# A change to a kernel

A Trainium2 kernel in Tile. Each change is traced through the code before it is run; then its result is given, and at the end why.

## The kernel

This version passes the check below.

~~~python
import math
from contextlib import ExitStack
import concourse.bass as bass
import concourse.tile as tile
from concourse import mybir
from concourse.masks import make_identity
from concourse._compat import with_exitstack
F32 = mybir.dt.float32
F32R = mybir.dt.float32r
F16 = mybir.dt.float16
BF16 = mybir.dt.bfloat16
AF = mybir.ActivationFunctionType
ALU = mybir.AluOpType
AX = mybir.AxisListType
PSUM = bass.MemoryType.PSUM
DRAM = bass.MemoryType.DRAM
P = 128
D = 512
S = 2048
DK = 256
NH = 8
DH = 32
BLK = 512
NBLK = S // BLK
NP = BLK // P
SB = 256
NSB = BLK // SB
PSB = SB // P
NS = 3
NM = 24
EPS_LN = 1e-5
EPS_RMS = 1.1920929e-07
ITERS = 50
TAU = 0.1
QK_CAP = 4096.0
V_CAP = 32768.0
M_UNIT = 16384.0
NEG = 32768.0
W_CAP = 4096.0
@with_exitstack
def gated_xattn_mhc_kernel(
    ctx: ExitStack,
    tc: tile.TileContext,
    x: bass.AP,
    xT: bass.AP,
    cx: bass.AP,
    mask: bass.AP,
    g_x: bass.AP,
    g_f: bass.AP,
    wqkT: bass.AP,
    bqk: bass.AP,
    wvT: bass.AP,
    bv: bass.AP,
    woT: bass.AP,
    bo: bass.AP,
    wmT: bass.AP,
    base: bass.AP,
    gate: bass.AP,
    wb: bass.AP,
    out: bass.AP,
):
    nc = tc.nc
    V, A, G, T, SY = nc.vector, nc.scalar, nc.gpsimd, nc.tensor, nc.sync
    B = x.shape[0]
    NTOT = B * NBLK
    const = ctx.enter_context(tc.tile_pool(name="const", bufs=1))
    dram = ctx.enter_context(tc.tile_pool(name="dram", bufs=1, space=DRAM))
    def ctile(shape, dt, name):
        return const.tile(shape, dt, tag=name, name=name)
    ident = ctile([P, P], F32, "ident")
    make_identity(nc, ident)
    sel = ctile([P, 32], F32, "sel")
    for g in range(4):
        V.tensor_copy(sel[32 * g : 32 * g + 32, :], ident[32 * g : 32 * g + 32, 32 * g : 32 * g + 32])
    eps_ln = ctile([P, 1], F32, "eps_ln")
    V.memset(eps_ln, EPS_LN)
    eps_rms = ctile([P, 1], F32, "eps_rms")
    V.memset(eps_rms, EPS_RMS)
    onesb = ctile([P, P], F32, "onesb")
    V.memset(onesb, 1.0)
    WqkH = ctile([P, 4, 512], F16, "WqkH")
    WqkL = ctile([P, 4, 512], F16, "WqkL")
    WvH = ctile([P, 4, DK], F32R, "WvH")
    WvL = ctile([P, 4, DK], F32R, "WvL")
    WoH = ctile([P, 2, 512], F32R, "WoH")
    WoL = ctile([P, 2, 512], F32R, "WoL")
    WbH = ctile([P, 4, 512], F16, "WbH")
    WbL = ctile([P, 4, 512], F16, "WbL")
    Wm = ctile([P, 16, 32], F32, "Wm")
    wsum = ctile([P, NM], F32, "wsum")
    bqs = ctile([P, 4], F32, "bqs")
    bvr = ctile([2, DK], F32R, "bvr")
    ones2 = ctile([2, P], F32R, "ones2")
    bor = ctile([3, 512], F32R, "bor")
    cs3 = ctile([3, 2], F32, "cs3")
    base_t = ctile([P, NM], F32, "base_t")
    maskT = ctile([P, B * 16], F32, "maskT")
    esc = ctile([P, B * 16], F32, "esc")
    ebi = ctile([P, B * 16], F32, "ebi")
    kap = ctile([P, 1], F32, "kap")
    vl1 = ctile([P, 2], F32, "vl1")
    tgf = ctile([P, 1], F32, "tgf")
    sg = ctile([P, 2], F32, "sg")
    ibw = ctile([P, 1], F32, "ibw")
    eye4 = ctile([P, 16], F32, "eye4")
    mrow_d = dram.tile([3, B * S], F32, tag="mrow_d", name="mrow_d")
    mneg_d = dram.tile([1, B * S], F16, tag="mneg_d", name="mneg_d")
    brow_d = dram.tile([5, 512], F32, tag="brow_d", name="brow_d")
    QS = [ctile([99, NH, SB], F16, f"QS{i}") for i in range(NS)]
    KS = [ctile([99, NH, SB], F16, f"KS{i}") for i in range(NS)]
    with tc.tile_pool(name="set", bufs=1) as st, tc.tile_pool(name="setp", bufs=1, space=PSUM) as sp:
        def stile(shape, dt, name):
            return st.tile(shape, dt, tag=name, name=name)
        for val, rows in ((NEG, [t[96:97] for t in QS]), (-M_UNIT, [r for t in KS for r in (t[97:98], t[98:99])])):
            crow = stile([1, NH, SB], F16, f"crow{int(val)}")
            V.memset(crow, val)
            for r in rows:
                SY.dma_start(r, crow)
        gx = stile([P, 1], F32, "gx")
        SY.dma_start(gx, g_x.partition_broadcast(P))
        gf = stile([P, 1], F32, "gf")
        SY.dma_start(gf, g_f.partition_broadcast(P))
        gt = stile([P, 1], F32, "gt")
        SY.dma_start(gt, gate.partition_broadcast(P))
        tgx = stile([P, 1], F32, "tgx")
        A.activation(tgx, gx, AF.Tanh)
        A.activation(tgf, gf, AF.Tanh)
        A.activation(sg[:, 0:1], gt, AF.Sigmoid)
        A.activation(sg[:, 1:2], gt, AF.Sigmoid, scale=-1.0)
        V.memset(eye4, 0.0)
        for i in range(4):
            V.tensor_copy(eye4[:, 5 * i : 5 * i + 1], onesb[:, 0:1])
        wq = stile([P, 4, 512], F32, "wq")
        SY.dma_start(wq, wqkT.rearrange("(c p) e -> p c e", p=P))
        bb = stile([P, 512], F32, "bb")
        SY.dma_start(bb, bqk.partition_broadcast(P))
        wab = stile([P, 4, 512], F32, "wab")
        V.scalar_tensor_tensor(wab, wq, -1.0, wq, ALU.mult, ALU.max)
        l1 = sp.tile([P, 512], F32, tag="l1", name="l1")
        for c in range(4):
            T.matmul(l1, onesb, wab[:, c, :], start=(c == 0), stop=(c == 3))
        bab = stile([P, 512], F32, "bab")
        V.scalar_tensor_tensor(bab, bb, -1.0, bb, ALU.mult, ALU.max)
        bnd = stile([P, 512], F32, "bnd")
        V.scalar_tensor_tensor(bnd, l1, math.sqrt(S), bab, ALU.mult, ALU.add)
        bmx = stile([P, 2], F32, "bmx")
        V.tensor_reduce(bmx, bnd.rearrange("p (t e) -> p t e", t=2), AX.X, ALU.max)
        V.tensor_scalar(bmx, bmx, 1e-18, 1.0 / QK_CAP, ALU.max, ALU.mult)
        al = stile([P, 2], F32, "al")
        V.reciprocal(al, bmx)
        V.tensor_tensor(kap, bmx[:, 0:1], bmx[:, 1:2], ALU.mult)
        V.tensor_scalar(kap, kap, 1.0 / math.sqrt(DH), None, ALU.mult)
        for c in range(4):
            for t in range(2):
                sl = slice(256 * t, 256 * t + 256)
                V.tensor_scalar(wq[:, c, sl], wq[:, c, sl], al[:, t : t + 1], None, ALU.mult)
        A.copy(WqkH, wq)
        V.tensor_tensor(WqkL, wq, WqkH, ALU.subtract)
        bcol = stile([P, 4], F32, "bcol")
        SY.dma_start(bcol, bqk.rearrange("(m p) -> p m", p=P))
        for t in range(2):
            V.tensor_scalar(bqs[:, 2 * t : 2 * t + 2], bcol[:, 2 * t : 2 * t + 2], al[:, t : t + 1], None, ALU.mult)
        wv = stile([P, 4, DK], F32, "wv")
        SY.dma_start(wv, wvT.rearrange("(c p) e -> p c e", p=P))
        A.copy(WvH, wv)
        V.tensor_tensor(WvL, wv, WvH.bitcast(F32), ALU.subtract)
        V.scalar_tensor_tensor(wab[:, :, :DK], wv, -1.0, wv, ALU.mult, ALU.max)
        lv = sp.tile([P, DK], F32, tag="lv", name="lv")
        for c in range(4):
            T.matmul(lv, onesb, wab[:, c, :DK], start=(c == 0), stop=(c == 3))
        V.tensor_reduce(vl1[:, 0:1], lv, AX.X, ALU.max)
        bvb = stile([P, DK], F32, "bvb")
        SY.dma_start(bvb, bv.partition_broadcast(P))
        V.tensor_reduce(vl1[:, 1:2], bvb, AX.X, ALU.max, apply_absolute_value=True)
        V.tensor_scalar(vl1, vl1, 1.0 / V_CAP, 1e-18, ALU.mult, ALU.add)
        bv1 = stile([1, DK], F32, "bv1")
        SY.dma_start(bv1, bv.rearrange("(o e) -> o e", o=1))
        bvh = stile([1, 2, 512], F32R, "bvh")
        V.tensor_copy(bvh[:, 0, :DK], bv1)
        V.tensor_tensor(bvh[:, 1, :DK], bv1, bvh[:, 0, :DK].bitcast(F32), ALU.subtract)
        for t in range(2):
            SY.dma_start(brow_d[t : t + 1, :DK], bvh[:, t, :DK].bitcast(F32))
        SY.dma_start(bvr.bitcast(F32), brow_d[0:2, :DK])
        V.tensor_copy(ones2, onesb[0:2, :])
        wo = stile([P, 2, 512], F32, "wo")
        SY.dma_start(wo, woT.rearrange("(c p) d -> p c d", p=P))
        V.tensor_scalar(wo, wo, tgx, None, ALU.mult)
        A.copy(WoH, wo)
        V.tensor_tensor(WoL, wo, WoH.bitcast(F32), ALU.subtract)
        bo32 = stile([1, 512], F32, "bo32")
        SY.dma_start(bo32, bo.rearrange("(o e) -> o e", o=1))
        V.tensor_scalar(bo32, bo32, tgx[0:1, :], None, ALU.mult)
        boh = stile([1, 2, 512], F32R, "boh")
        V.tensor_copy(boh[:, 0, :], bo32)
        V.tensor_tensor(boh[:, 1, :], bo32, boh[:, 0, :].bitcast(F32), ALU.subtract)
        for t, r in ((0, 2), (1, 3), (0, 4)):
            SY.dma_start(brow_d[r : r + 1, :], boh[:, t, :].bitcast(F32))
        SY.dma_start(bor.bitcast(F32), brow_d[2:5, :])
        wbr = stile([P, 4, 512], F32, "wbr")
        SY.dma_start(wbr, wb.rearrange("(c p) e -> p c e", p=P))
        wmx = stile([P, 1], F32, "wmx")
        V.tensor_reduce(wmx, wbr.rearrange("p c e -> p (c e)"), AX.X, ALU.max, apply_absolute_value=True)
        wms = sp.tile([P, 1], F32, tag="wms", name="wms")
        T.matmul(wms, onesb, wmx, start=True, stop=True)
        V.tensor_scalar(ibw, wms, 1e-18, 1.0 / W_CAP, ALU.max, ALU.mult)
        sbw = stile([P, 1], F32, "sbw")
        V.reciprocal(sbw, ibw)
        V.tensor_scalar(wbr, wbr, sbw, None, ALU.mult)
        A.copy(WbH, wbr)
        V.tensor_tensor(WbL, wbr, WbH, ALU.subtract)
        V.memset(Wm, 0.0)
        V.memset(Wm[:, :, NM : NM + 1], 1.0)
        SY.dma_start(Wm[:, :, 0:NM], wmT.rearrange("(c p) m -> p c m", p=P))
        ws = sp.tile([P, 32], F32, tag="ws", name="ws")
        for k in range(16):
            T.matmul(ws, onesb, Wm[:, k, :], start=(k == 0), stop=(k == 15))
        A.copy(wsum, ws[:, :NM])
        SY.dma_start(base_t, base.partition_broadcast(P))
        V.memset(cs3[:, 0:1], 1.0)
        V.tensor_copy(cs3[:, 1:2], ident[0:3, 2:3])
        V.tensor_tensor(cs3[:, 0:1], cs3[:, 0:1], cs3[:, 1:2], ALU.subtract)
        mk = stile([B, S], F32, "mk")
        SY.dma_start(mk, mask)
        mh = stile([B, 2, S], F32R, "mh")
        V.tensor_copy(mh[:, 0, :], mk)
        V.tensor_tensor(mh[:, 1, :], mk, mh[:, 0, :].bitcast(F32), ALU.subtract)
        for r, t in ((0, 0), (1, 0), (2, 1)):
            SY.dma_start(mrow_d[r : r + 1, :].rearrange("o (b s) -> (o b) s", b=B), mh[:, t, :].bitcast(F32))
        on = stile([B, S], F32, "on")
        V.tensor_scalar(on, mk, 0.0, None, ALU.is_gt)
        ng = stile([B, S], F16, "ng")
        V.tensor_scalar(ng, on, 1.0, NEG, ALU.subtract, ALU.mult)
        SY.dma_start(mneg_d.rearrange("o (b s) -> (o b) s", b=B), ng)
        mkt = stile([B * 16, P], F32, "mkt")
        SY.dma_start(mkt, mask.rearrange("b (k w) -> (b k) w", w=P))
        mT = sp.tile([P, B * 16], F32, tag="mT", name="mT")
        T.transpose(mT, mkt, ident[: B * 16, : B * 16])
        V.tensor_copy(maskT, mT)
        onT = stile([P, B * 16], F32, "onT")
        V.tensor_scalar(onT, maskT, 0.0, None, ALU.is_gt)
        anp = sp.tile([P, B * 16], F32, tag="anp", name="anp")
        T.matmul(anp, onesb, onT, start=True, stop=True)
        any_ = stile([P, B * 16], F32, "any_")
        V.tensor_scalar(any_, anp, 0.0, None, ALU.is_gt)
        V.tensor_scalar(esc, onT, kap, None, ALU.mult)
        V.tensor_tensor(ebi, onT, any_, ALU.subtract)
        V.tensor_scalar(ebi, ebi, 1e9, None, ALU.mult)
    xp_ = ctx.enter_context(tc.tile_pool(name="xp", bufs=4))
    lnp = ctx.enter_context(tc.tile_pool(name="lnp", bufs=3))
    xsp = ctx.enter_context(tc.tile_pool(name="xsp", bufs=2))
    xnp = ctx.enter_context(tc.tile_pool(name="xnp", bufs=2))
    xhp = ctx.enter_context(tc.tile_pool(name="xhp", bufs=5))
    evp = ctx.enter_context(tc.tile_pool(name="evp", bufs=2))
    ctp = ctx.enter_context(tc.tile_pool(name="ctp", bufs=3))
    cth = ctx.enter_context(tc.tile_pool(name="cth", bufs=2))
    xtp = ctx.enter_context(tc.tile_pool(name="xtp", bufs=2))
    ep = ctx.enter_context(tc.tile_pool(name="ep", bufs=2))
    op_ = ctx.enter_context(tc.tile_pool(name="op", bufs=2))
    gp = ctx.enter_context(tc.tile_pool(name="gp", bufs=1))
    mp = ctx.enter_context(tc.tile_pool(name="mp", bufs=2))
    fp = ctx.enter_context(tc.tile_pool(name="fp", bufs=2))
    f1 = ctx.enter_context(tc.tile_pool(name="f1", bufs=1))
    skp = ctx.enter_context(tc.tile_pool(name="skp", bufs=1))
    qdp = ctx.enter_context(tc.tile_pool(name="qdp", bufs=3, space=DRAM))
    x1d = ctx.enter_context(tc.tile_pool(name="x1d", bufs=4, space=DRAM))
    ps_s = ctx.enter_context(tc.tile_pool(name="ps_s", bufs=2, space=PSUM))
    ps_p = ctx.enter_context(tc.tile_pool(name="ps_p", bufs=2, space=PSUM))
    ps_f = ctx.enter_context(tc.tile_pool(name="ps_f", bufs=1, space=PSUM))
    ps_t = ctx.enter_context(tc.tile_pool(name="ps_t", bufs=1, space=PSUM))
    NV = 4
    VH = [ctile([P, NH, 33], F16, f"VH{i}") for i in range(NV)]
    VL = [ctile([P, NH, 32], F16, f"VL{i}") for i in range(NV)]
    for t in VH:
        V.memset(t[:, :, 32:33], 1.0)
    sinv = [ctile([P, 2], F32, f"sinv{i}") for i in range(NV)]
    EXP_SET = "natural_log_exp_and_others"
    A.preload_act_table_set(EXP_SET)
    xtile = {}
    rawx = {}
    nmean = {}
    rstd1 = {}
    nb1 = {}
    sq2 = {}
    x1s = {}
    G4 = {}
    ob = {}
    def rsqrt(pool, v, eps, n, name):
        r = pool.tile([P, n], F32, tag=f"{name}_r", name=f"{name}_r")
        A.activation(r, v, AF.Ln, bias=eps)
        A.activation(r, r, AF.Exp, scale=-0.5)
        t = pool.tile([P, n], F32, tag=f"{name}_t", name=f"{name}_t")
        V.tensor_tensor(t, r, r, ALU.mult)
        u = pool.tile([P, n], F32, tag=f"{name}_u", name=f"{name}_u")
        V.scalar_tensor_tensor(u, v, eps, t, ALU.add, ALU.mult)
        V.tensor_scalar(u, u, -0.5, 1.5, ALU.mult, ALU.add)
        V.tensor_tensor(r, r, u, ALU.mult)
        return r
    def load_x(n):
        b, k = divmod(n, NBLK)
        t = xp_.tile([P, 4, BLK], F32, tag="xt", name="xt")
        SY.dma_start(t, x[b, :, k * BLK : (k + 1) * BLK].rearrange("(c p) s -> p c s", p=P))
        xtile[n] = t
    def stats(b):
        lg = ps_t.tile([P, 512], F32, tag="t", name="lgx")
        for k in range(16):
            xt_ = xtp.tile([P, 512], F32, tag="xTt", name="xTt")
            SY.dma_start(xt_, xT[b, k * P : (k + 1) * P, :])
            g = k % 4
            T.matmul(lg[32 * g : 32 * g + 32, :], Wm[:, k, :], xt_, start=(k < 4), stop=(k >= 12))
        lgs = xsp.tile([P, 512], F32, tag="xs", name="lgs")
        A.copy(lgs, lg)
        rp = ps_t.tile([P, 4, 32], F32, tag="t", name="rawp")
        for c in range(4):
            T.matmul(rp[:, c, :], lgs[:, c * P : (c + 1) * P], sel, start=True, stop=True)
        rw = lnp.tile([P, 4, 32], F32, tag="rawx", name="rawx")
        V.tensor_copy(rw, rp)
        rawx[b] = rw
        nm = lnp.tile([P, 4], F32, tag="nmean", name="nmean")
        V.tensor_scalar(nm, rw[:, :, NM], -1.0 / S, None, ALU.mult)
        nmean[b] = nm
        yield
        sq = lnp.tile([P, 4, 2], F32, tag="sq1", name="sq1")
        for c in range(4):
            for k in range(2):
                xs = xsp.tile([P, 1024], F32, tag="xs", name="xs")
                SY.dma_start(xs, x[b, c * P : (c + 1) * P, k * 1024 : (k + 1) * 1024])
                A.activation(xs, xs, AF.Square, bias=nm[:, c : c + 1], accum_out=sq[:, c, k : k + 1])
            if c == 1:
                yield
        var = lnp.tile([P, 4], F32, tag="var1", name="var1")
        V.tensor_tensor(var, sq[:, :, 0], sq[:, :, 1], ALU.add)
        V.tensor_scalar(var, var, 1.0 / S, None, ALU.mult)
        r = rsqrt(lnp, var, eps_ln, 4, "ln1")
        nb = lnp.tile([P, 4], F32, tag="nb1", name="nb1")
        V.tensor_tensor(nb, nm, r, ALU.mult)
        rstd1[b], nb1[b] = r, nb
        yield
    qds = {}
    def proj(n):
        b, k = divmod(n, NBLK)
        xt = xtile[n]
        hs, ls = [], []
        for c in range(4):
            xn = xnp.tile([P, BLK], F32, tag="xn", name="xn")
            G.tensor_scalar(xn, xt[:, c, :], rstd1[b][:, c : c + 1], nb1[b][:, c : c + 1], ALU.mult, ALU.add)
            h = xhp.tile([P, BLK], F16, tag="xh", name="xh")
            A.copy(h, xn)
            l = xhp.tile([P, BLK], F16, tag="xl", name="xl")
            G.tensor_tensor(l, xn, h, ALU.subtract)
            hs.append(h)
            ls.append(l)
        qd = qdp.tile([2, 4, 2, P, BLK], F16, tag="qd", name="qd")
        qds[n] = qd
        for m in range(4):
            ps = ps_p.tile([P, BLK], F32, tag="p", name="qk")
            ms = slice(m * P, (m + 1) * P)
            for c in range(4):
                T.matmul(ps, WqkH[:, c, ms], hs[c], start=(c == 0), stop=False)
                T.matmul(ps, WqkH[:, c, ms], ls[c], start=False, stop=False)
                T.matmul(ps, WqkL[:, c, ms], hs[c], start=False, stop=(c == 3))
            ev = evp.tile([P, 2, BLK], F16, tag="ev", name="ev")
            A.activation(ev[:, 0, :], ps, AF.Identity, bias=bqs[:, m : m + 1])
            V.scalar_tensor_tensor(ev[:, 1, :], ps, bqs[:, m : m + 1], ev[:, 0, :], ALU.add, ALU.subtract)
            SY.dma_start(qd[m // 2, 0:2, m % 2].rearrange("t p s -> p t s"), ev)
            yield
    def stack(m):
        n, j = divmod(m, NSB)
        i = m % NS
        qd = qds[n]
        for dst, side, parts in ((QS[i], 0, (0, 1, 0)), (KS[i], 1, (0, 0, 1))):
            for r, t in enumerate(parts):
                SY.dma_start(
                    dst[32 * r : 32 * r + 32, :, :],
                    qd[side, t, :, :, j * SB : (j + 1) * SB].rearrange("m (h r) s -> r (m h) s", r=DH),
                )
        off = n * BLK + j * SB
        SY.dma_start(KS[i][96:97, :, :], mneg_d[:, off : off + SB].unsqueeze(1).broadcast_to([1, NH, SB]))
    def vproj(t):
        b, p = divmod(t, 16)
        ct = ctp.tile([P, 4, P], F32, tag="ct", name="ct")
        SY.dma_start(ct, cx[b, :, p * P : (p + 1) * P].rearrange("(c p) s -> p c s", p=P))
        ch = cth.tile([P, 4, P], F32R, tag="ch", name="ch")
        am = cth.tile([P, 1], F32, tag="am", name="am")
        V.tensor_reduce(am, ct.rearrange("p c s -> p (c s)"), AX.X, ALU.max, apply_absolute_value=True)
        A.copy(ch, ct)
        cl = cth.tile([P, 4, P], F32R, tag="cl", name="cl")
        G.tensor_tensor(cl, ct, ch.bitcast(F32), ALU.subtract)
        ps = ps_p.tile([P, BLK], F32, tag="p", name="vp")
        amp = ps[:, DK : DK + 1]
        T.matmul(amp, onesb, am, start=True, stop=True)
        si = sinv[t % NV]
        V.tensor_scalar(si[:, 0:1], amp, vl1[:, 0:1], vl1[:, 1:2], ALU.mult, ALU.add)
        V.reciprocal(si[:, 1:2], si[:, 0:1])
        for c in range(4):
            T.matmul(ps[:, :DK], ch[:, c, :], WvH[:, c, :], start=(c == 0), stop=False)
            T.matmul(ps[:, :DK], ch[:, c, :], WvL[:, c, :], start=False, stop=False)
            T.matmul(ps[:, :DK], cl[:, c, :], WvH[:, c, :], start=False, stop=False)
        T.matmul(ps[:, :DK], ones2, bvr, start=False, stop=True)
        vv = ps[:, :DK].rearrange("p (h d) -> p h d", d=DH)
        vh = VH[t % NV][:, :, 0:32]
        A.activation(vh, vv, AF.Copy, scale=si[:, 1:2])
        V.scalar_tensor_tensor(VL[t % NV], vv, si[:, 1:2], vh, ALU.mult, ALU.subtract)
    mxs = {}
    def smax(t):
        m, p = divmod(t, PSB)
        q, kk = QS[m % NS], KS[m % NS]
        if p == 0:
            mxs[m] = mp.tile([P, NH, PSB], F32, tag="mx", name="mx")
        mx = mxs[m]
        sl = slice(p * P, (p + 1) * P)
        sc = ps_s.tile([P, NH, P], F32, tag="s", name="smax")
        for h in range(NH):
            T.matmul(sc[:, h, :], q[0:97, h, sl], kk[0:97, h, sl], start=True, stop=True)
        V.tensor_reduce(mx[:, :, p], sc, AX.X, ALU.max)
        if p < PSB - 1:
            return
        V.tensor_scalar(mx, mx, -NEG * M_UNIT, 1.0 / M_UNIT, ALU.max, ALU.mult)
        mt = sc[0 : NH * PSB, 0, :]
        T.transpose(mt, mx.rearrange("p h n -> p (h n)"), ident)
        mh = mp.tile([NH * PSB, 2, P], F16, tag="mh", name="mh")
        A.copy(mh[:, 0, :], mt)
        V.tensor_tensor(mh[:, 1, :], mt, mh[:, 0, :], ALU.subtract)
        for r in range(2):
            SY.dma_start(q[97 + r : 98 + r, :, :].rearrange("o h s -> o (h s)"), mh[:, r, :])
    es = {}
    def expo(t):
        m, p = divmod(t, PSB)
        q, kk = QS[m % NS], KS[m % NS]
        sl = slice(p * P, (p + 1) * P)
        sc = ps_s.tile([P, NH, P], F32, tag="s", name="sT")
        for h in range(NH):
            T.matmul(sc[:, h, :], kk[0:99, h, sl], q[0:99, h, sl], start=True, stop=True)
        e32 = ep.tile([P, NH, P], F32, tag="e32", name="e32")
        A.activation(e32, sc, AF.Exp, bias=ebi[:, t : t + 1], scale=esc[:, t : t + 1])
        eh = ep.tile([P, NH, P], F16, tag="eh", name="eh")
        A.activation(eh, sc, AF.Exp, bias=ebi[:, t : t + 1], scale=esc[:, t : t + 1])
        el = e32.rearrange("p h s -> p (h s)").bitcast(F16)[:, 0 : NH * P].rearrange("p (h s) -> p h s", h=NH)
        V.tensor_tensor(el, e32, eh, ALU.subtract)
        es[t] = (eh, el)
    def attv(t):
        n, p = divmod(t, NP)
        if p == 0:
            ob[n] = op_.tile([P, NP, DK + 1], F32, tag="o", name="o")
        o = ob[n]
        eh, el = es.pop(t)
        u = ps_t.tile([P, NH, 33], F32, tag="t", name="u")
        vh, vl = VH[t % NV], VL[t % NV]
        for h in range(NH):
            T.matmul(u[:, h, :], eh[:, h, :], vh[:, h, :], start=True, stop=False)
            T.matmul(u[:, h, 0:32], eh[:, h, :], vl[:, h, :], start=False, stop=False)
            T.matmul(u[:, h, :], el[:, h, :], vh[:, h, :], start=False, stop=True)
        r = mp.tile([P, NH], F32, tag="rc", name="rc")
        V.reciprocal(r, u[:, :, 32])
        V.scalar_tensor_tensor(
            o[:, p, 0:DK].rearrange("p (h d) -> p h d", d=DH),
            u[:, :, 0:32],
            sinv[t % NV][:, 0:1],
            r.unsqueeze(2).broadcast_to([P, NH, DH]),
            ALU.mult,
            ALU.mult,
        )
    def outp(n):
        b, k = divmod(n, NBLK)
        o = ob.pop(n)
        gi = A.activation(o[:, :, 0:DK], o[:, :, 0:DK], AF.Gelu)
        with tc.issue_after(gi.ins), tc.high_priority():
            A.preload_act_table_set(EXP_SET)
        j0 = n * NP
        for p in range(NP):
            G.tensor_scalar(o[:, p, 0:DK], o[:, p, 0:DK], maskT[:, j0 + p : j0 + p + 1], None, ALU.mult)
        G.tensor_copy(o[:, :, DK], maskT[:, j0 : j0 + NP])
        g4 = ps_t.tile([P, DK + 1], F32, tag="t", name="g4")
        for p in range(NP):
            T.matmul(g4[32 * p : 32 * p + 32, :], Wm[:, k * NP + p, :], o[:, p, :], start=True, stop=True)
        if k == 0:
            g4s = lnp.tile([P, DK + 1], F32, tag="g4s", name="g4s")
            V.tensor_copy(g4s, g4)
            G4[b] = g4s
        else:
            V.tensor_tensor(G4[b], g4, G4[b], ALU.add)
        mr = gp.tile([3, BLK], F32R, tag="mr", name="mr")
        SY.dma_start(mr.bitcast(F32), mrow_d[:, n * BLK : (n + 1) * BLK])
        ghs, gls = [], []
        for e in range(2):
            gt_ = ps_t.tile([P, BLK], F32, tag="t", name="gT")
            for p in range(NP):
                T.transpose(gt_[:, p * P : (p + 1) * P], o[:, p, e * P : (e + 1) * P], ident)
            gh = gp.tile([P, BLK], F32R, tag=f"gh{e}", name="gh")
            A.copy(gh, gt_)
            gl = gp.tile([P, BLK], F32R, tag=f"gl{e}", name="gl")
            V.tensor_tensor(gl, gt_, gh.bitcast(F32), ALU.subtract)
            ghs.append(gh)
            gls.append(gl)
        if k == 0:
            sq2[b] = lnp.tile([P, 4, NBLK], F32, tag="sq2", name="sq2")
            x1s[b] = x1d.tile([D, S], F32, tag="x1s", name="x1s")
        xt = xtile.pop(n)
        yield
        for c in range(4):
            ps = ps_p.tile([P, BLK], F32, tag="p", name="op")
            cs = slice(c * P, (c + 1) * P)
            for e in range(2):
                T.matmul(ps, WoH[:, e, cs], ghs[e], start=(e == 0), stop=False)
                T.matmul(ps, WoH[:, e, cs], gls[e], start=False, stop=False)
                T.matmul(ps, WoL[:, e, cs], ghs[e], start=False, stop=False)
            T.matmul(ps, bor[:, cs], mr, start=False, stop=True)
            V.tensor_tensor(xt[:, c, :], ps, xt[:, c, :], ALU.add)
            jk = f1.tile([P, BLK], BF16, tag="junk", name="junk2")
            A.activation(jk, xt[:, c, :], AF.Square, bias=nmean[b][:, c : c + 1], accum_out=sq2[b][:, c, k : k + 1])
            if c < 3:
                yield
        SY.dma_start(x1s[b][:, k * BLK : (k + 1) * BLK].rearrange("(c p) s -> p c s", p=P), xt)
    def ffn(bs):
        nb_ = len(bs)
        NT = 4 * nb_
        tg = ""
        raw = f1.tile([P, NT, 32], F32, tag="raw" + tg, name="raw")
        sqv = f1.tile([P, NT], F32, tag="sqv" + tg, name="sqv")
        m1 = f1.tile([P, NT], F32, tag="m1" + tg, name="m1")
        for bi, b in enumerate(bs):
            gtp = ps_f.tile([P, 3, 32], F32, tag="t", name="gtp")
            for e in range(2):
                T.matmul(gtp[:, e, :], G4[b][:, e * P : (e + 1) * P], sel, start=True, stop=True)
            T.matmul(gtp[0:3, 2, :], G4[b][:, DK : DK + 1].broadcast_to([P, 3]), sel, start=True, stop=True)
            gth = f1.tile([P, 2, 32], F32R, tag="gth", name="gth")
            V.tensor_copy(gth, gtp[:, 0:2, :])
            gtl = f1.tile([P, 2, 32], F32R, tag="gtl", name="gtl")
            V.tensor_tensor(gtl, gtp[:, 0:2, :], gth.bitcast(F32), ALU.subtract)
            ch3 = f1.tile([3, 32], F32R, tag="ch3", name="ch3")
            V.tensor_copy(ch3, gtp[0:3, 2, :])
            cl3 = f1.tile([3, 32], F32, tag="cl3", name="cl3")
            V.tensor_tensor(cl3, gtp[0:3, 2, :], ch3.bitcast(F32), ALU.subtract)
            V.tensor_scalar(cl3, cl3, cs3[:, 1:2], None, ALU.mult)
            c3 = f1.tile([3, 32], F32R, tag="c3", name="c3")
            V.scalar_tensor_tensor(c3, ch3.bitcast(F32), cs3[:, 0:1], cl3, ALU.mult, ALU.add)
            la = ps_f.tile([32, 512], F32, tag="t", name="la")
            for e in range(2):
                T.matmul(la, gth[:, e, :], WoH[:, e, :], start=(e == 0), stop=False)
                T.matmul(la, gth[:, e, :], WoL[:, e, :], start=False, stop=False)
                T.matmul(la, gtl[:, e, :], WoH[:, e, :], start=False, stop=False)
            T.matmul(la, c3, bor, start=False, stop=True)
            las = fp.tile([P, 512], F32, tag="xpre", name="las", bufs=1)[0:32, :]
            A.copy(las, la)
            lt = ps_f.tile([P, 4, 32], F32, tag="t", name="lt")
            for c in range(4):
                T.transpose(lt[:, c, :], las[:, c * P : (c + 1) * P], ident[:32, :32])
            V.tensor_tensor(raw[:, 4 * bi : 4 * bi + 4, :], lt, rawx[b], ALU.add)
            V.tensor_reduce(sqv[:, 4 * bi : 4 * bi + 4], sq2[b], AX.X, ALU.add)
            V.tensor_copy(m1[:, 4 * bi : 4 * bi + 4], nmean[b])
            yield
        def tl(n, name, shape=None):
            return skp.tile(shape or [P, NT, n], F32, tag=name + tg, name=name)
        mean = tl(1, "mean", [P, NT])
        V.tensor_scalar(mean, raw[:, :, NM], 1.0 / S, None, ALU.mult)
        dm = tl(1, "dm", [P, NT])
        V.tensor_tensor(dm, mean, m1, ALU.add)
        V.tensor_tensor(dm, dm, dm, ALU.mult)
        var = tl(1, "var", [P, NT])
        V.scalar_tensor_tensor(var, sqv, 1.0 / S, dm, ALU.mult, ALU.subtract)
        V.tensor_scalar(var, var, 0.0, None, ALU.max)
        rstd = rsqrt(skp, var, eps_ln, NT, "ln2" + tg)
        ms = tl(1, "ms", [P, NT])
        V.tensor_tensor(ms, rstd, rstd, ALU.mult)
        V.tensor_tensor(ms, ms, var, ALU.mult)
        rrms = rsqrt(skp, ms, eps_rms, NT, "rms" + tg)
        sc_ = tl(1, "sc_", [P, NT])
        V.tensor_tensor(sc_, rrms, rstd, ALU.mult)
        def bc(t, n):
            return t.unsqueeze(2).broadcast_to([P, NT, n])
        lg = tl(NM, "lg")
        V.tensor_tensor(lg, bc(mean, NM), wsum.unsqueeze(1).broadcast_to([P, NT, NM]), ALU.mult)
        V.tensor_tensor(lg, raw[:, :, 0:NM], lg, ALU.subtract)
        V.tensor_tensor(lg, lg, bc(sc_, NM), ALU.mult)
        V.tensor_tensor(lg, lg, base_t.unsqueeze(1).broadcast_to([P, NT, NM]), ALU.add)
        pp = lg[:, :, 16:24].rearrange("p n (w j) -> p n w j", j=4)
        mx = tl(2, "mx2")
        mxb = mx.unsqueeze(3).broadcast_to([P, NT, 2, 4])
        V.tensor_reduce(mx, pp, AX.X, ALU.max)
        hp = tl(8, "hp")
        hp4 = hp.rearrange("p n (w j) -> p n w j", j=4)
        b4 = lambda t: t.unsqueeze(2).broadcast_to([P, t.shape[1], 4])
        V.tensor_tensor(hp4, pp, mxb, ALU.subtract)
        A.activation(hp, hp, AF.Exp)
        V.tensor_reduce(mx, hp4, AX.X, ALU.add)
        V.reciprocal(mx, mx)
        V.tensor_tensor(hp4, hp4, mxb, ALU.mult)
        L = tl(16, "L")
        V.tensor_scalar(L, lg[:, :, 0:16], 1.0 / TAU, None, ALU.mult)
        E = tl(16, "E")
        sm = tl(4, "sm")
        rows = L.rearrange("p n (i j) -> p (n i) j", j=4)
        erow = E.rearrange("p n (i j) -> p (n i) j", j=4)
        smf = sm.rearrange("p n i -> p (n i)")
        L4 = L.rearrange("p n (i j) -> p n i j", j=4)
        E4 = E.rearrange("p n (i j) -> p n i j", j=4)
        colb = sm.unsqueeze(2).broadcast_to([P, NT, 4, 4])
        for it in range(ITERS):
            for ax in range(2):
                if it == 0:
                    if True:
                        V.tensor_reduce(sm if ax else smf, rows if ax == 0 else L4.rearrange("p n i j -> p n j i"), AX.X, ALU.max)
                    if ax == 0:
                        V.tensor_tensor(rows, rows, b4(smf), ALU.subtract)
                    else:
                        V.tensor_tensor(L4, L4, colb, ALU.subtract)
                A.activation(E, L, AF.Exp)
                if ax == 0:
                    V.tensor_reduce(smf, erow, AX.X, ALU.add)
                else:
                    V.tensor_reduce(sm, E4.rearrange("p n i j -> p n j i"), AX.X, ALU.add)
                A.activation(sm, sm, AF.Ln)
                if ax == 0:
                    V.tensor_tensor(rows, rows, b4(smf), ALU.subtract)
                else:
                    V.tensor_tensor(L4, L4, colb, ALU.subtract)
                yield
        A.activation(E, L, AF.Exp)
        V.tensor_scalar(E, E, sg[:, 0:1], None, ALU.mult)
        V.scalar_tensor_tensor(E, eye4.unsqueeze(1).broadcast_to([P, NT, 16]), sg[:, 1:2], E, ALU.mult, ALU.add)
        rt = tl(1, "rt", [P, NT])
        V.tensor_scalar(rt, rstd, tgf, None, ALU.mult)
        V.tensor_reduce(smf, erow, AX.X, ALU.add)
        V.tensor_tensor(sm, sm, bc(rt, 4), ALU.mult)
        nmn = tl(1, "nmn", [P, NT])
        V.tensor_scalar(nmn, mean, -1.0, None, ALU.mult)
        V.tensor_tensor(sm, sm, bc(nmn, 4), ALU.mult)
        V.tensor_tensor(E, E, bc(rt, 16), ALU.mult)
        V.tensor_tensor(E, E, eye4.unsqueeze(1).broadcast_to([P, NT, 16]), ALU.add)
        pre = tl(4, "pre")
        V.tensor_tensor(pre, hp[:, :, 0:4], bc(rstd, 4), ALU.mult)
        prc = tl(1, "prc", [P, NT])
        V.tensor_reduce(prc, pre, AX.X, ALU.add)
        V.tensor_tensor(prc, prc, nmn, ALU.mult)
        post = tl(4, "post")
        V.tensor_scalar(post, hp[:, :, 4:8], tgf, ibw, ALU.mult, ALU.mult)
        yield
        for bi, b in enumerate(bs):
            yield from mix(b, bi, (E, sm, pre, prc, post))
    def mix(b, bi, maps):
        E, cst, pre, prc, post = maps
        for c in range(4):
            n = 4 * bi + c
            x1 = []
            for j in range(4):
                t = fp.tile([P, 512], F32, tag="x1", name="x1", bufs=5)
                SY.dma_start(t, x1s[b][c * P : (c + 1) * P, 512 * j : 512 * j + 512])
                x1.append(t)
            xp = fp.tile([P, 512], F32, tag="xpre", name="xpre", bufs=1)
            A.activation(xp, x1[0], AF.Identity, scale=pre[:, n, 0:1], bias=prc[:, n : n + 1])
            for j in range(1, 4):
                V.scalar_tensor_tensor(xp, x1[j], pre[:, n, j : j + 1], xp, ALU.mult, ALU.add)
            pt = ps_f.tile([P, 4, P], F32, tag="t", name="xpT")
            for e in range(4):
                T.transpose(pt[:, e, :], xp[:, e * P : (e + 1) * P], ident)
            ph = fp.tile([P, 4, P], F16, tag="ph", name="ph", bufs=1)
            A.copy(ph, pt)
            pl = fp.tile([P, 4, P], F16, tag="pl", name="pl", bufs=1)
            V.tensor_tensor(pl, pt, ph, ALU.subtract)
            yield
            y = ps_f.tile([P, 512], F32, tag="t", name="y")
            for e in range(4):
                T.matmul(y, ph[:, e, :], WbH[:, e, :], start=(e == 0), stop=False)
                T.matmul(y, ph[:, e, :], WbL[:, e, :], start=False, stop=False)
                T.matmul(y, pl[:, e, :], WbH[:, e, :], start=False, stop=(e == 3))
            for i in range(4):
                w = fp.tile([P, 512], F32, tag="w", name="w")
                A.activation(w, x1[0], AF.Identity, scale=E[:, n, 4 * i : 4 * i + 1], bias=cst[:, n, i : i + 1])
                for j in range(1, 4):
                    V.scalar_tensor_tensor(w, x1[j], E[:, n, 4 * i + j : 4 * i + j + 1], w, ALU.mult, ALU.add)
                V.scalar_tensor_tensor(w, y, post[:, n, i : i + 1], w, ALU.mult, ALU.add)
                SY.dma_start(out[b, c * P : (c + 1) * P, 512 * i : 512 * i + 512], w)
                yield
    GROUPS = [tuple(range(i, min(i + 2, B))) for i in range(0, B - 2, 2)] + [(b,) for b in range(max(B - 2, 0), B)]
    LAST = {g[-1]: g for g in GROUPS}
    NT_ = NTOT * NP
    work = []
    def run(gen, steps=None):
        for _ in gen:
            pass
    run(stats(0))
    for n in range(min(2, NTOT)):
        load_x(n)
    run(proj(0))
    stack(0)
    vproj(0)
    stack(1)
    vproj(1)
    smax(0)
    smax(1)
    fillers = []
    ffns = []
    total = {}
    for t in range(NT_ + NP):
        n, p = divmod(t, NP)
        b, k = divmod(n, NBLK)
        if t < NT_:
            if p == 0:
                if n + 2 < NTOT:
                    load_x(n + 2)
                if n + 1 < NTOT:
                    pj = proj(n + 1)
                if k == 1 and b + 1 < B:
                    sgen = stats(b + 1)
            if n + 1 < NTOT:
                next(pj, None)
            expo(t)
        if t >= 1 and t - 1 < NT_:
            attv(t - 1)
        if p == 0 and 1 <= n <= NTOT:
            og = outp(n - 1)
            oi = n - 1
        if t + 2 < NT_:
            vproj(t + 2)
            if p == 1 and n + 1 < NTOT:
                run(pj)
                stack(NSB * (n + 1))
            if p == 3:
                stack(NSB * (n + 1) + 1)
            smax(t + 2)
        if b + 1 < B and k in (1, 2):
            next(sgen, None)
        if n >= 1:
            next(og, None)
            if p == 3:
                run(og)
                bb_ = oi // NBLK
                if oi % NBLK == NBLK - 1 and bb_ in LAST:
                    ffns.append(ffn(LAST[bb_]))
        for _ in range(5):
            while ffns and next(ffns[0], 0) == 0:
                ffns.pop(0)
    for f in ffns:
        run(f)
def _layout(inputs):
    import numpy as np
    a = {k: np.asarray(v) for k, v in inputs.items()}
    c = np.ascontiguousarray
    f = "L0_ffn_"
    t = "L0_xattn_"
    return {
        "x": c(a["x"]),
        "xT": c(a["x"].transpose(0, 2, 1)),
        "cx": c(a["ctx_4096"]),
        "mask": c(a["mask_Bx1x4096_ff1"].reshape(a["x"].shape[0], -1)),
        "g_x": c(a["g_xattn"]),
        "g_f": c(a["g_ffn"]),
        "wqkT": c(np.concatenate([a[t + "Wq"], a[t + "Wk"]], 0).T),
        "bqk": c(np.concatenate([a[t + "bq"], a[t + "bk"]], 0)),
        "wvT": c(a[t + "Wv"].T),
        "bv": c(a[t + "bv"]),
        "woT": c(a[t + "Wo"].T),
        "bo": c(a[t + "bo"]),
        "wmT": c(np.concatenate([a[f + "W_res"], a[f + "W_pre"], a[f + "W_post"]], 0).T),
        "base": c(np.concatenate([a[f + "H_res_base"].reshape(-1), a[f + "H_pre_base"], a[f + "H_post_base"]], 0)),
        "gate": c(a[f + "gate"]),
        "wb": c(a[f + "W_branch"]),
    }
def kernel(**inputs):
    import numpy as _np
    import concourse.bacc as _bacc
    import concourse.tile as _tile
    from concourse import mybir as _mybir
    from concourse.bass_utils import run_bass_kernel_spmd as _run
    nc = _bacc.Bacc("TRN2", target_bir_lowering=False, num_devices=1)
    arrays, args = {}, []
    for name, a in _layout(inputs).items():
        arrays[f"in_{name}_dram"] = a
        args.append(nc.dram_tensor(f"in_{name}_dram", a.shape, _mybir.dt.from_np(a.dtype), kind="ExternalInput").ap())
    shape = tuple(_np.asarray(inputs["x"]).shape)
    args.append(nc.dram_tensor("out_0_dram", shape, _mybir.dt.from_np(_np.dtype("float32")), kind="ExternalOutput").ap())
    with _tile.TileContext(nc) as tc:
        gated_xattn_mhc_kernel(tc, *args)
    r = _run(nc, [arrays], core_ids=[0])
    return r.results[0]["out_0_dram"]
~~~

## The check

Each version is built for the chip and then run in the instruction-level simulator with its race detector on. The run must end, and the outputs must be finite and agree with the reference within bounds. A version can fail by a data race, a semaphore race, a deadlock, NaN or inf, wrong values, a read of memory that it has not written, or a refusal by the build. The simulator fills memory that was never written with NaN and refuses most reads of bytes that still belong to an earlier tile. Tile gives a tile its slot at its first write; tiles of one tag take their slots in the order in which the code first writes them, while other ready work may be reordered; a deadlock over slots is found when the kernel is built.

## Change 1, to the kernel above

~~~diff
--- before.py
+++ after.py
@@ -245,15 +245,15 @@
         V.tensor_scalar(esc, onT, kap, None, ALU.mult)
         V.tensor_tensor(ebi, onT, any_, ALU.subtract)
         V.tensor_scalar(ebi, ebi, 1e9, None, ALU.mult)
-    xp_ = ctx.enter_context(tc.tile_pool(name="xp", bufs=4))
+    xp_ = ctx.enter_context(tc.tile_pool(name="xp", bufs=16))
     lnp = ctx.enter_context(tc.tile_pool(name="lnp", bufs=3))
     xsp = ctx.enter_context(tc.tile_pool(name="xsp", bufs=2))
     xnp = ctx.enter_context(tc.tile_pool(name="xnp", bufs=2))
     xhp = ctx.enter_context(tc.tile_pool(name="xhp", bufs=5))
     evp = ctx.enter_context(tc.tile_pool(name="evp", bufs=2))
-    ctp = ctx.enter_context(tc.tile_pool(name="ctp", bufs=3))
+    ctp = ctx.enter_context(tc.tile_pool(name="ctp", bufs=2))
     cth = ctx.enter_context(tc.tile_pool(name="cth", bufs=2))
-    xtp = ctx.enter_context(tc.tile_pool(name="xtp", bufs=2))
+    xtp = ctx.enter_context(tc.tile_pool(name="xtp", bufs=4))
     ep = ctx.enter_context(tc.tile_pool(name="ep", bufs=2))
     op_ = ctx.enter_context(tc.tile_pool(name="op", bufs=2))
     gp = ctx.enter_context(tc.tile_pool(name="gp", bufs=1))
@@ -297,18 +297,29 @@
         return r
     def load_x(n):
         b, k = divmod(n, NBLK)
-        t = xp_.tile([P, 4, BLK], F32, tag="xt", name="xt")
-        SY.dma_start(t, x[b, :, k * BLK : (k + 1) * BLK].rearrange("(c p) s -> p c s", p=P))
-        xtile[n] = t
+        xtile[n] = []
+        for c in range(4):
+            t = xp_.tile([P, BLK], F32, tag="xt", name="xt")
+            SY.dma_start(t, x[b, c * P : (c + 1) * P, k * BLK : (k + 1) * BLK])
+            xtile[n].append(t)
     def stats(b):
-        lg = ps_t.tile([P, 512], F32, tag="t", name="lgx")
-        for k in range(16):
-            xt_ = xtp.tile([P, 512], F32, tag="xTt", name="xTt")
-            SY.dma_start(xt_, xT[b, k * P : (k + 1) * P, :])
-            g = k % 4
-            T.matmul(lg[32 * g : 32 * g + 32, :], Wm[:, k, :], xt_, start=(k < 4), stop=(k >= 12))
-        lgs = xsp.tile([P, 512], F32, tag="xs", name="lgs")
-        A.copy(lgs, lg)
+        lgs = xsp.tile([P, 512], F32, tag="lgs", name="lgs", bufs=1)
+        for q4 in range(4):
+            xts = []
+            for g in range(4):
+                xt_ = xtp.tile([P, 512], F32, tag="xTt", name="xTt")
+                k = 4 * q4 + g
+                SY.dma_start(xt_, xT[b, k * P : (k + 1) * P, :])
+                xts.append(xt_)
+            yield
+            lg = ps_t.tile([P, 512], F32, tag="t", name="lgx")
+            for g in range(4):
+                T.matmul(lg[32 * g : 32 * g + 32, :], Wm[:, 4 * q4 + g, :], xts[g], start=True, stop=True)
+            if q4 == 0:
+                V.tensor_copy(lgs, lg)
+            else:
+                V.tensor_tensor(lgs, lg, lgs, ALU.add)
+            yield
         rp = ps_t.tile([P, 4, 32], F32, tag="t", name="rawp")
         for c in range(4):
             T.matmul(rp[:, c, :], lgs[:, c * P : (c + 1) * P], sel, start=True, stop=True)
@@ -322,11 +333,10 @@
         sq = lnp.tile([P, 4, 2], F32, tag="sq1", name="sq1")
         for c in range(4):
             for k in range(2):
-                xs = xsp.tile([P, 1024], F32, tag="xs", name="xs")
+                xs = xsp.tile([P, 1024], F32, tag="xs", name="xs", bufs=1)
                 SY.dma_start(xs, x[b, c * P : (c + 1) * P, k * 1024 : (k + 1) * 1024])
                 A.activation(xs, xs, AF.Square, bias=nm[:, c : c + 1], accum_out=sq[:, c, k : k + 1])
-            if c == 1:
-                yield
+            yield
         var = lnp.tile([P, 4], F32, tag="var1", name="var1")
         V.tensor_tensor(var, sq[:, :, 0], sq[:, :, 1], ALU.add)
         V.tensor_scalar(var, var, 1.0 / S, None, ALU.mult)
@@ -342,7 +352,7 @@
         hs, ls = [], []
         for c in range(4):
             xn = xnp.tile([P, BLK], F32, tag="xn", name="xn")
-            G.tensor_scalar(xn, xt[:, c, :], rstd1[b][:, c : c + 1], nb1[b][:, c : c + 1], ALU.mult, ALU.add)
+            G.tensor_scalar(xn, xt[c], rstd1[b][:, c : c + 1], nb1[b][:, c : c + 1], ALU.mult, ALU.add)
             h = xhp.tile([P, BLK], F16, tag="xh", name="xh")
             A.copy(h, xn)
             l = xhp.tile([P, BLK], F16, tag="xl", name="xl")
@@ -400,28 +410,23 @@
         vh = VH[t % NV][:, :, 0:32]
         A.activation(vh, vv, AF.Copy, scale=si[:, 1:2])
         V.scalar_tensor_tensor(VL[t % NV], vv, si[:, 1:2], vh, ALU.mult, ALU.subtract)
-    mxs = {}
     def smax(t):
         m, p = divmod(t, PSB)
         q, kk = QS[m % NS], KS[m % NS]
-        if p == 0:
-            mxs[m] = mp.tile([P, NH, PSB], F32, tag="mx", name="mx")
-        mx = mxs[m]
         sl = slice(p * P, (p + 1) * P)
         sc = ps_s.tile([P, NH, P], F32, tag="s", name="smax")
         for h in range(NH):
             T.matmul(sc[:, h, :], q[0:97, h, sl], kk[0:97, h, sl], start=True, stop=True)
-        V.tensor_reduce(mx[:, :, p], sc, AX.X, ALU.max)
-        if p < PSB - 1:
-            return
+        mx = mp.tile([P, NH], F32, tag="mx", name="mx")
+        V.tensor_reduce(mx, sc, AX.X, ALU.max)
         V.tensor_scalar(mx, mx, -NEG * M_UNIT, 1.0 / M_UNIT, ALU.max, ALU.mult)
-        mt = sc[0 : NH * PSB, 0, :]
-        T.transpose(mt, mx.rearrange("p h n -> p (h n)"), ident)
-        mh = mp.tile([NH * PSB, 2, P], F16, tag="mh", name="mh")
+        mt = sc[0:NH, 0, :]
+        T.transpose(mt, mx, ident)
+        mh = mp.tile([NH, 2, P], F16, tag="mh", name="mh")
         A.copy(mh[:, 0, :], mt)
         V.tensor_tensor(mh[:, 1, :], mt, mh[:, 0, :], ALU.subtract)
         for r in range(2):
-            SY.dma_start(q[97 + r : 98 + r, :, :].rearrange("o h s -> o (h s)"), mh[:, r, :])
+            SY.dma_start(q[97 + r : 98 + r, :, sl], mh[:, r, :])
     es = {}
     def expo(t):
         m, p = divmod(t, PSB)
@@ -473,7 +478,7 @@
         for p in range(NP):
             T.matmul(g4[32 * p : 32 * p + 32, :], Wm[:, k * NP + p, :], o[:, p, :], start=True, stop=True)
         if k == 0:
-            g4s = lnp.tile([P, DK + 1], F32, tag="g4s", name="g4s")
+            g4s = lnp.tile([P, DK + 1], F32, tag="g4s", name="g4s", bufs=2)
             V.tensor_copy(g4s, g4)
             G4[b] = g4s
         else:
@@ -504,50 +509,53 @@
                 T.matmul(ps, WoH[:, e, cs], gls[e], start=False, stop=False)
                 T.matmul(ps, WoL[:, e, cs], ghs[e], start=False, stop=False)
             T.matmul(ps, bor[:, cs], mr, start=False, stop=True)
-            V.tensor_tensor(xt[:, c, :], ps, xt[:, c, :], ALU.add)
+            V.tensor_tensor(xt[c], ps, xt[c], ALU.add)
             jk = f1.tile([P, BLK], BF16, tag="junk", name="junk2")
-            A.activation(jk, xt[:, c, :], AF.Square, bias=nmean[b][:, c : c + 1], accum_out=sq2[b][:, c, k : k + 1])
-            if c < 3:
-                yield
-        SY.dma_start(x1s[b][:, k * BLK : (k + 1) * BLK].rearrange("(c p) s -> p c s", p=P), xt)
+            A.activation(jk, xt[c], AF.Square, bias=nmean[b][:, c : c + 1], accum_out=sq2[b][:, c, k : k + 1])
+            SY.dma_start(x1s[b][cs, k * BLK : (k + 1) * BLK], xt[c])
+            yield
+    raws = {}
+    def rawmap(b):
+        gtp = ps_t.tile([P, 3, 32], F32, tag="t", name="gtp")
+        for e in range(2):
+            T.matmul(gtp[:, e, :], G4[b][:, e * P : (e + 1) * P], sel, start=True, stop=True)
+        T.matmul(gtp[0:3, 2, :], G4[b][:, DK : DK + 1].broadcast_to([P, 3]), sel, start=True, stop=True)
+        gth = f1.tile([P, 2, 32], F32R, tag="gth", name="gth")
+        V.tensor_copy(gth, gtp[:, 0:2, :])
+        gtl = f1.tile([P, 2, 32], F32R, tag="gtl", name="gtl")
+        V.tensor_tensor(gtl, gtp[:, 0:2, :], gth.bitcast(F32), ALU.subtract)
+        ch3 = f1.tile([3, 32], F32R, tag="ch3", name="ch3")
+        V.tensor_copy(ch3, gtp[0:3, 2, :])
+        cl3 = f1.tile([3, 32], F32, tag="cl3", name="cl3")
+        V.tensor_tensor(cl3, gtp[0:3, 2, :], ch3.bitcast(F32), ALU.subtract)
+        V.tensor_scalar(cl3, cl3, cs3[:, 1:2], None, ALU.mult)
+        c3 = f1.tile([3, 32], F32R, tag="c3", name="c3")
+        V.scalar_tensor_tensor(c3, ch3.bitcast(F32), cs3[:, 0:1], cl3, ALU.mult, ALU.add)
+        la = ps_t.tile([32, 512], F32, tag="t", name="la")
+        for e in range(2):
+            T.matmul(la, gth[:, e, :], WoH[:, e, :], start=(e == 0), stop=False)
+            T.matmul(la, gth[:, e, :], WoL[:, e, :], start=False, stop=False)
+            T.matmul(la, gtl[:, e, :], WoH[:, e, :], start=False, stop=False)
+        T.matmul(la, c3, bor, start=False, stop=True)
+        las = ep.tile([P, 512], F32, tag="eh", name="las")[0:32, :]
+        A.copy(las, la)
+        lt = ps_t.tile([P, 4, 32], F32, tag="t", name="lt")
+        for c in range(4):
+            T.transpose(lt[:, c, :], las[:, c * P : (c + 1) * P], ident[:32, :32])
+        rw = lnp.tile([P, 4, 34], F32, tag="raw", name="raw")
+        V.tensor_tensor(rw[:, :, 0:32], lt, rawx[b], ALU.add)
+        V.tensor_reduce(rw[:, :, 32], sq2[b], AX.X, ALU.add)
+        V.tensor_copy(rw[:, :, 33], nmean[b])
+        raws[b] = rw
     def ffn(bs):
         nb_ = len(bs)
         NT = 4 * nb_
         tg = ""
-        raw = f1.tile([P, NT, 32], F32, tag="raw" + tg, name="raw")
-        sqv = f1.tile([P, NT], F32, tag="sqv" + tg, name="sqv")
-        m1 = f1.tile([P, NT], F32, tag="m1" + tg, name="m1")
+        raw = f1.tile([P, NT, 34], F32, tag="raw" + tg, name="raw")
         for bi, b in enumerate(bs):
-            gtp = ps_f.tile([P, 3, 32], F32, tag="t", name="gtp")
-            for e in range(2):
-                T.matmul(gtp[:, e, :], G4[b][:, e * P : (e + 1) * P], sel, start=True, stop=True)
-            T.matmul(gtp[0:3, 2, :], G4[b][:, DK : DK + 1].broadcast_to([P, 3]), sel, start=True, stop=True)
-            gth = f1.tile([P, 2, 32], F32R, tag="gth", name="gth")
-            V.tensor_copy(gth, gtp[:, 0:2, :])
-            gtl = f1.tile([P, 2, 32], F32R, tag="gtl", name="gtl")
-            V.tensor_tensor(gtl, gtp[:, 0:2, :], gth.bitcast(F32), ALU.subtract)
-            ch3 = f1.tile([3, 32], F32R, tag="ch3", name="ch3")
-            V.tensor_copy(ch3, gtp[0:3, 2, :])
-            cl3 = f1.tile([3, 32], F32, tag="cl3", name="cl3")
-            V.tensor_tensor(cl3, gtp[0:3, 2, :], ch3.bitcast(F32), ALU.subtract)
-            V.tensor_scalar(cl3, cl3, cs3[:, 1:2], None, ALU.mult)
-            c3 = f1.tile([3, 32], F32R, tag="c3", name="c3")
-            V.scalar_tensor_tensor(c3, ch3.bitcast(F32), cs3[:, 0:1], cl3, ALU.mult, ALU.add)
-            la = ps_f.tile([32, 512], F32, tag="t", name="la")
-            for e in range(2):
-                T.matmul(la, gth[:, e, :], WoH[:, e, :], start=(e == 0), stop=False)
-                T.matmul(la, gth[:, e, :], WoL[:, e, :], start=False, stop=False)
-                T.matmul(la, gtl[:, e, :], WoH[:, e, :], start=False, stop=False)
-            T.matmul(la, c3, bor, start=False, stop=True)
-            las = fp.tile([P, 512], F32, tag="xpre", name="las", bufs=1)[0:32, :]
-            A.copy(las, la)
-            lt = ps_f.tile([P, 4, 32], F32, tag="t", name="lt")
-            for c in range(4):
-                T.transpose(lt[:, c, :], las[:, c * P : (c + 1) * P], ident[:32, :32])
-            V.tensor_tensor(raw[:, 4 * bi : 4 * bi + 4, :], lt, rawx[b], ALU.add)
-            V.tensor_reduce(sqv[:, 4 * bi : 4 * bi + 4], sq2[b], AX.X, ALU.add)
-            V.tensor_copy(m1[:, 4 * bi : 4 * bi + 4], nmean[b])
-            yield
+            V.tensor_copy(raw[:, 4 * bi : 4 * bi + 4, :], raws[b])
+        sqv, m1 = raw[:, :, 32], raw[:, :, 33]
+        yield
         def tl(n, name, shape=None):
             return skp.tile(shape or [P, NT, n], F32, tag=name + tg, name=name)
         mean = tl(1, "mean", [P, NT])
@@ -677,54 +685,58 @@
     def run(gen, steps=None):
         for _ in gen:
             pass
+    load_x(0)
     run(stats(0))
-    for n in range(min(2, NTOT)):
-        load_x(n)
     run(proj(0))
+    load_x(1)
     stack(0)
-    vproj(0)
+    for t in range(2):
+        vproj(t)
+        smax(t)
+    pj = proj(1)
+    for _ in range(3):
+        next(pj)
     stack(1)
-    vproj(1)
-    smax(0)
-    smax(1)
-    fillers = []
     ffns = []
-    total = {}
+    og = sgen = None
     for t in range(NT_ + NP):
         n, p = divmod(t, NP)
         b, k = divmod(n, NBLK)
         if t < NT_:
-            if p == 0:
-                if n + 2 < NTOT:
-                    load_x(n + 2)
-                if n + 1 < NTOT:
-                    pj = proj(n + 1)
-                if k == 1 and b + 1 < B:
-                    sgen = stats(b + 1)
-            if n + 1 < NTOT:
-                next(pj, None)
+            if p == 2 and n + 2 < NTOT:
+                load_x(n + 2)
             expo(t)
-        if t >= 1 and t - 1 < NT_:
+        if 1 <= t <= NT_:
             attv(t - 1)
-        if p == 0 and 1 <= n <= NTOT:
-            og = outp(n - 1)
-            oi = n - 1
-        if t + 2 < NT_:
-            vproj(t + 2)
-            if p == 1 and n + 1 < NTOT:
+        if t < NT_:
+            if p == 0 and n + 1 < NTOT:
                 run(pj)
                 stack(NSB * (n + 1))
-            if p == 3:
+            if p == 2 and n + 1 < NTOT:
                 stack(NSB * (n + 1) + 1)
-            smax(t + 2)
-        if b + 1 < B and k in (1, 2):
-            next(sgen, None)
-        if n >= 1:
+            if p == 3 and n + 2 < NTOT:
+                pj = proj(n + 2)
+            if t + 2 < NT_:
+                smax(t + 2)
+                vproj(t + 2)
+            if k == 0 and p == 0 and b + 1 < B:
+                sgen = stats(b + 1)
+            if p != 0:
+                next(pj, None)
+            if sgen:
+                next(sgen, None)
+                next(sgen, None)
+        if p == 0 and 1 <= n:
+            og = outp(n - 1)
+            next(og)
+        if og:
             next(og, None)
-            if p == 3:
-                run(og)
-                bb_ = oi // NBLK
-                if oi % NBLK == NBLK - 1 and bb_ in LAST:
+        if n >= 1 and p == 3:
+            run(og)
+            bb_, kk_ = divmod(n - 1, NBLK)
+            if kk_ == NBLK - 1:
+                rawmap(bb_)
+                if bb_ in LAST:
                     ffns.append(ffn(LAST[bb_]))
         for _ in range(5):
             while ffns and next(ffns[0], 0) == 0:
~~~

### Trace

**Step 1. The hunks in order.**
- Pools: `xp` 4→16 bufs, `ctp` 3→2, `xtp` 2→4.
- `load_x`: four `[P, BLK]` tiles of tag `xt` per block.
- `stats`: four PSUM tiles `lgx` (one slot of `ps_t`), summed into SBUF `lgs` (own tag, one slot). `xs` has one slot, and there are more yields.
- `proj`: reads `xt[c]`.
- `smax`: `mx`, transpose, `mh` and row DMAs per tile t, no longer per pair.
- `outp`: `g4s` has 2 slots; `xt[c]` is stored per chunk.
- `rawmap` leaves `ffn`: PSUM moves from `ps_f` to `ps_t`, `las` moves to tag `eh` of `ep`, and the result goes to `raw` in `lnp`, 34 columns.
- Driver: order of `load_x`, `stack`, `proj`, `smax`, `vproj`, `stats`, `outp`, `rawmap`.

**Step 2. Slots of `xt`.** Is a slot taken before its holder is finished? `load_x(n + 2)` runs at t=4n+2. Blocks n+1, n and n-1 are then live, with `outp(n-1)` under way, giving 12 tiles. The four new ones reuse block n-2, whose `run(og)` was traced at t=4n-1. At t=2 blocks 0, 1, 2 make 12 tiles; at t=6 block 3 makes 16; at t=10 block 4 takes block 0, whose last store is at t=7. Sixteen suffices with no cycle.

**Step 3. `stats` contents.** For q4=0, k=0..3 load four tiles into the four `xtp` slots. The matmuls write quadrants 0, 32, 64, 96 with `start=True, stop=True`, so all 128 partitions of `lg` are written, and `V.tensor_copy(lgs, lg)` covers it. For q4=1..3, `V.tensor_tensor(lgs, lg, lgs, ALU.add)` has one PSUM input. The Trainium skill (PSUM page) says a VectorE instruction may take at most one tensor input from PSUM, which holds here. `sel` then folds the four groups, giving the same sum as before. Each `lg` is read before the next yield, so the single `ps_t` slot is never held across a yield.

**Step 4. When `rstd1[b+1]` exists.** Yields: 8 in the q4 loop, 1 after `nmean`, 4 in the c loop, 1 at the end, with `rstd1` set just before the 14th. `sgen` starts at t=16b and gets two nexts per trip: 14 are reached at t=16b+6. Its first consumer is `proj(4(b+1))`, created at n=4b+2, p=3, t=16b+11, and stepped in that trip. `xtile` of that block was loaded at t=16b+10. The names exist before use.

**Step 5. `QS`/`KS` rotation, NS=3.** Prologue: `stack(0)`, smax 0 and 1, then `stack(1)`. At t=0: `expo(0)`, rest of `proj(1)`, `stack(2)`, `smax(2)` (m=1, stacked). At t=2: `expo(2)`, then `stack(3)` into slot 0, whose readers `expo(0)` and `expo(1)` are already traced; `smax(4)` uses m=2. At t=4: `expo(4)`, `stack(4)` into slot 1 after `expo(3)`; `smax(6)` uses m=3. Middle, t=4n: `stack(2n+2)` evicts 2n-1, last read by `expo(4n-1)`; at 4n+2 `stack(2n+3)` evicts 2n, last read by `expo(4n+1)`. The last blocks are guarded by `n + 1 < NTOT`, and `smax` by `t + 2 < NT_`. No live operand is overwritten.

**Step 6. Per-tile max rows.** `mt = sc[0:NH, 0, :]` is [8,128], and the transpose of `mx` [128,8] with `ident` fits it. It overwrites scores only after the reduce that produced `mx`. `mh[:, r, :]` has row h; the destination `q[97 + r : 98 + r, :, sl]` is [1,8,128] with steps inside one partition, so row h lands at head h, columns `sl`. Could the unequal ranks be refused? The old pair was [1,2048] against [16,128], so equal shapes are not demanded, and the element order here agrees after the size-1 axis is dropped. `expo(t)` reads exactly the columns that `smax(t)` filled.

**Step 7. V tiles.** At trip t, `vproj(t+2)` writes set (t+2)%4, last used by `attv(t-2)`, traced at t-1. `ct` with two slots is consumed within one `vproj`.

**Step 8. `las` in tag `eh`: slot deadlock?** `las` is 512·4=2048 B, the same as `eh` 8·128·2. At a p=3 trip `eh(t)` is live, and `eh(t-1)` was freed by `attv(t-1)`. `las` takes that slot and is done after the `lt` transposes. `expo(t+1)` comes before `attv(t)`, so it needs the `las` slot; its release depends on `la`, `lt` and the copy, all traced before. `lt` needs only `la` evacuated. Even if it were given the slot of `eh(t)`, `attv(t)` needs nothing from `eh(t+1)`. No cycle either way.

**Step 9. `ps_t` and `ps_f`.** In `rawmap`, `gtp` is last read by `cl3` before `la`, `la` by `las`, and `lt` by the add. `ps_f` now holds only `xpT` and `y`, and only `ffns[0]` advances. The banks stay at 4+2+1+1=8.

**Step 10. `raws`.** Columns 0:32, 32 and 33 are all written before `V.tensor_copy(raw[...], raws[b])`. `sq2[b]` is complete because `rawmap` follows `run(og)` of k=3. With three slots, pairs are read when their `ffn` starts. For B=4: raws 0 and 1 at t=19 and 35 are read at 35; raws 2 and 3 arrive at 51 and 67. `raw` 3 takes a freed slot. `rawx`, `nmean` (b and b+1 live) and `g4s` (written at 16b+4, last read at 16b+19, next at 16b+20) fit.

**Step 11. `outp`.** At p=0, `attv(4n-1)` is already traced; `next(og)` plus another reach c=0, and then one chunk runs per trip. `sqv, m1` are strided [P,NT] views, legal inputs. The tail trips t=NT_..NT_+3 run the last `outp` and `rawmap`.

**Step 12. SBUF bytes, 32-byte padding, B=4.** Const is about 69792. Pools: xp 32768, lnp 6144, xsp 6144, xnp 4096, xhp 10240, evp 4096, ctp 4096, cth 8256, xtp 8192, ep 12288, op 8256, gp 10240, mp 1152, fp 18432, f1 3008, skp 2944, sum 140352. Total 210144 against about 208 KiB: about 2,700 left. The net growth is about 512 B: +4096 +1632 −2048 −2048 −1056 −64. B=8 adds 768 and still fits.

**Step 13. Weighing.** No fault was found. The riskiest new access is `las` in the `eh` ring between `expo(t)` and `expo(t+1)`, closed by `es.pop(t)` in `attv(t-1)` having freed the other slot. Next is the thin SBUF margin. The forecast is that the version passes.

Verdict before the run: it passes the check (chance of passing: 85 in 100).

### Result

The version passed the check.

## Why change 1 passed

A near version deadlocked:

~~~text
DeadlockException: Deadlock detected!
Tile xs_3700 (needed by I-3701, InstDMACopy from kernel.py::337) is waiting for a slot of tag 'xs' (without tag= or offset=, a tile's tag is its name) of pool 'xsp' (bufs=1); all of that tag's slots are held by xs_3697.
Tile las_3531 (needed by I-3532, InstTensorCopy from kernel.py::541) is waiting for a slot of tag 'lgs' of pool 'xsp' (bufs=1); all of that tag's slots are held by lgs_3051.
Tile e32_3760 (needed by I-3761, InstActivation from kernel.py::439) is waiting for a slot of tag 'e32' (without tag= or offset=, a tile's tag is its name) of pool 'ep' (bufs=2); all of that tag's slots are held by e32_3362, e32_3551.
[cut]
~~~

From that version to this one:

~~~diff
--- before.py
+++ after.py
@@ -538,5 +538,5 @@
             T.matmul(la, gtl[:, e, :], WoH[:, e, :], start=False, stop=False)
         T.matmul(la, c3, bor, start=False, stop=True)
-        las = xsp.tile([P, 512], F32, tag="lgs", name="las", bufs=1)[0:32, :]
+        las = ep.tile([P, 512], F32, tag="eh", name="las")[0:32, :]
         A.copy(las, la)
         lt = ps_t.tile([P, 4, 32], F32, tag="t", name="lt")
~~~

The riskiest place is the buffer for `las` in `rawmap(b)`, traced at t=16b+19. `las = ep.tile([P, 512], F32, tag="eh", name="las")[0:32, :]` keeps it right: `attv(t-1)`, earlier in that trip, has the last readers of `eh(t-1)`, so one of two slots can come free. `eh(t+1)` comes later and waits only for `las`'s own transposes.

The near version put `las` in tag `lgs`, `bufs=1`. `stats(b+2)` starts at t=16b+16 with two steps per trip, so eight are done when `rawmap(b)` is traced. All four partial sums are in `lgs`, but its last readers, `T.matmul(rp[:, c, :], lgs[:, c * P : (c + 1) * P], sel, start=True, stop=True)`, belong to the ninth step, in the next trip. `rp` shares the single `ps_t` slot of tag `t` and is first written after `lt`. So `las` waits for `lgs`, `lgs` for `rp`, `rp` for `lt`, and `lt` reads `las`.

The message names the first link, `las_3531` held off by `lgs_3051`; the others are read from the code. The `xs` and `e32` waits are likely consequences. The deciding rule, first writes of a tag in code order, is the task's statement about Tile.

On a chip. No chip run of this version is shown, and a pass in the simulator leaves that open.

The trace in hindsight. The forecast was right. Step 8 decided it, by checking that a slot of `eh` comes free without anything traced after `las`; steps 3 and 9 support it for the single `ps_t` slot. One wording is false, in step 13: "closed by `es.pop(t)` in `attv(t-1)` having freed the other slot". `es.pop` only removes a dictionary entry; the release follows the last matmuls of `attv(t-1)` that read `eh(t-1)`. The conclusion stands.

Recounted and correct: 14 steps of `stats`, 16 `xt` slots, 8 banks, 210144 bytes with about 2,700 left, net growth 512. The pass settles the doubts over unequal DMA ranks and the thin space margin, for the shapes checked; the batch size that was run is not printed, so the B=4 and B=8 totals stay arithmetic.

To carry over. When a temporary is moved into a single-slot tag shared with a generator's tile, find whether that tile's last reader is traced after the temporary and needs another single slot that the temporary's consumer must use first.
